# A change to a kernel

A Trainium2 kernel in raw Bass. Each change is traced through the code before it is run; then its result is given, and at the end why.

## The inputs

From the reference program:

~~~python
kernel_name = 'mk_dlrm_tower_d1_rec_r8_f79c23'
~~~

The reference program's inputs, by name, type and shape:

~~~text
r_dense_features: float32 [2048, 128]
ids: int32 [2048, 26]
tbl_0: float32 [1000, 128]
tbl_1: float32 [12500, 128]
tbl_2: float32 [1000, 128]
tbl_3: float32 [125000, 128]
tbl_4: float32 [1250, 128]
tbl_5: float32 [1000, 128]
tbl_6: float32 [12500, 128]
tbl_7: float32 [12500, 128]
tbl_8: float32 [1000, 128]
tbl_9: float32 [1250, 128]
tbl_10: float32 [1250, 128]
tbl_11: float32 [1000, 128]
tbl_12: float32 [1000, 128]
tbl_13: float32 [1250, 128]
tbl_14: float32 [12500, 128]
tbl_15: float32 [1000, 128]
tbl_16: float32 [12500, 128]
tbl_17: float32 [1000, 128]
tbl_18: float32 [12500, 128]
tbl_19: float32 [12500, 128]
tbl_20: float32 [1000, 128]
tbl_21: float32 [1000, 128]
tbl_22: float32 [1250, 128]
tbl_23: float32 [1000, 128]
tbl_24: float32 [1250, 128]
tbl_25: float32 [1000, 128]
W_top1: float32 [607, 512]
b_top1: float32 [512]
W_top2: float32 [512, 256]
b_top2: float32 [256]
W_top3: float32 [256, 1]
~~~

## The kernel

This version passes the check below.

~~~python
import numpy as np
import concourse.bass as bass
from concourse import mybir
from contextlib import ExitStack
BATCH, DIM, TABLES = 2048, 128, 26
VOCAB = [1000, 12500, 1000, 125000, 1250, 1000, 12500, 12500, 1000, 1250, 1250, 1000, 1000, 1250,
         12500, 1000, 12500, 1000, 12500, 12500, 1000, 1000, 1250, 1000, 1250, 1000]
FEATURES = TABLES + 1
PAIRS = FEATURES * (FEATURES - 1) // 2
HIDDEN1, HIDDEN2 = 512, 256
LOOKUPS = 9
LOOKED_UP = [t for t in range(TABLES) if VOCAB[t] == 1000][:LOOKUPS]
GATHERED = [t for t in range(TABLES) if t not in LOOKED_UP]
ORDER = [0] + [t + 1 for t in GATHERED] + [t + 1 for t in LOOKED_UP]
def pair_rows():
    rows = []
    for r in range(FEATURES):
        for s in range(r + 1, FEATURES):
            a, b = sorted((ORDER[r], ORDER[s]))
            rows.append(DIM + a * FEATURES - a * (a + 1) // 2 + (b - a - 1))
    return rows
def dlrm_tower(nc, dense, ids_gathered, ids_looked_up, tables, w1_dense, w1_pairs, b1, w2, b2, w3,
               out):
    fp32, fp32r = mybir.dt.float32, mybir.dt.float32r
    i32, u32 = mybir.dt.int32, mybir.dt.uint32
    ALU, ACT = mybir.AluOpType, mybir.ActivationFunctionType
    TILE, TILES = 128, 4
    BLOCK = TILE * TILES
    BLOCKS = BATCH // BLOCK
    NG = len(GATHERED)
    ROWED = NG + 1
    EMBED = [list(range(f, min(f + 4, ROWED))) for f in range(0, ROWED, 4)]
    bank_of = {f: e for e, features in enumerate(EMBED) for f in features}
    CHUNKS = 8
    TROWS = 1000 // CHUNKS
    SIDE = FEATURES - 1
    HALF = 16
    GRAMS = TILE // 4 // HALF * TILES
    KCH = [128, 128, PAIRS - 256, DIM]
    N1, N2 = HIDDEN1 // 128, HIDDEN2 // 128
    ONE_HOTS = 9
    assert LOOKUPS * CHUNKS % ONE_HOTS == 0
    EARLY = 2
    lookups = [("lookup", i, h) for i in range(LOOKUPS) for h in range(2)]
    early, halves = lookups[:2 * EARLY], lookups[2 * EARLY:]
    embeds = [("embed", t, e) for t in range(TILES - 2) for e in range(len(EMBED))]
    PARTS = ((3,), (0,), (1, 2))
    LAST = len(PARTS) - 1
    own = [[("layer1", 0, 0)], [("layer1", 1, 0)], [("z", 0), ("z", 1)], [("z", 2)],
           [("layer1", 0, 1)], [("layer1", 1, 1)], [("layer1", 0, 2)], [("layer1", 1, 2)],
           [("layer1", 2, p) for p in range(3)], [("layer1", 3, p) for p in range(3)], "E",
           [("layer2", 0)], [("layer2", 1)], "E", [("layer3",)], "E", "E", "E", "E", "E", "E"]
    TAIL = [("place", i) for i in range(EARLY)] + [("z", 3), ("pair", 1)] + halves[:1]
    spaces = own.count("E")
    for k, steps in enumerate(own):
        if steps == "E":
            n = len(embeds) // spaces
            spaces, steps, embeds = spaces - 1, embeds[:n], embeds[n:]
        TAIL += steps
        upto = -(-(k + 1) * len(halves) // len(own))
        if "E" in own[k + 1:k + 2]:
            upto += upto % 2
        TAIL += [s for s in halves[:upto] if s not in TAIL]
    assert len(TAIL) == len(set(TAIL))
    BODY = [("gram", 0), ("gram", 1), ("gram", 2)] + [("embed", 2, e) for e in range(len(EMBED))]
    BODY += [("gram", 3), ("gram", 4)] + early + [("embed", 3, e) for e in range(len(EMBED))]
    BODY += [("pair", 0), ("split", EARLY + 1)] + [("gram", n) for n in range(5, GRAMS)]
    EMB_USES = [s for s in TAIL + BODY if s[0] == "embed" or (s in halves and s[2] == 1)]
    MIX_USES = [("gram", n) for n in range(GRAMS)] + [s for s in TAIL if s[0] == "z"]
    MLP_USES = [("place", i) for i in range(EARLY)] + [("layer1", n) for n in range(N1)] + \
        [("layer2", n) for n in range(N2)] + [("layer3",), ("none",)]
    assert len(MLP_USES) % 2 == 0
    assert len(EMB_USES) % 3 == 0 and len(MIX_USES) % 3 == 0
    PAIR_TILES = [slice(0, TILES // 2), slice(TILES // 2, TILES)]
    PAIR_ACT = 11
    first_pair = [r * SIDE - r * (r - 1) // 2 for r in range(SIDE)]
    ctx = ExitStack()
    with ctx:
        def sb(name, shape, dt=fp32):
            return ctx.enter_context(nc.sbuf_tensor(name, shape, dt))
        def sem(name):
            return ctx.enter_context(nc.semaphore(name))
        def banks(name, n):
            return [ctx.enter_context(nc.psum_tensor(f"{name}{i}", [128, 512], fp32)) for i in range(n)]
        emb = sb("emb", [128, BLOCK, FEATURES])
        shared_at = nc.sbuf_base
        shared = sb("shared", [128, 2 * N1 * BLOCK])
        gram = nc.alloc_sbuf_tensor_at("gram", [128, SIDE, 128], fp32, offset=shared_at)
        h1h = nc.alloc_sbuf_tensor_at("h1h", [128, N1, BLOCK], fp32r, offset=shared_at)
        h1l = nc.alloc_sbuf_tensor_at("h1l", [128, N1, BLOCK], fp32r, offset=shared_at + N1 * BLOCK * 4)
        rows = sb("rows", [128, TILES, NG, DIM])
        dense_rows = sb("dense_rows", [128, TILES, DIM])
        shared_z_at = nc.sbuf_base
        shared_z = sb("shared_z", [128, TILES * SIDE * 32])
        turned = nc.alloc_sbuf_tensor_at("turned", [128, TILES, SIDE, 32], u32, offset=shared_z_at)
        zh = nc.alloc_sbuf_tensor_at("zh", [128, 3, BLOCK], fp32r, offset=shared_z_at)
        zl = nc.alloc_sbuf_tensor_at("zl", [128, 3, BLOCK], fp32r, offset=shared_z_at + 3 * BLOCK * 4)
        dense_h = sb("dense_h", [128, BLOCK], fp32r)
        dense_l = sb("dense_l", [128, BLOCK], fp32r)
        pairs = sb("pairs", [128, 4, PAIRS])
        gather_ids = sb("gather_ids", [128, TILES, NG], i32)
        w1h = sb("w1h", [128, 4, HIDDEN1], fp32r)
        w1l = sb("w1l", [128, 4, HIDDEN1], fp32r)
        w2h = sb("w2h", [128, N1, HIDDEN2], fp32r)
        w2l = sb("w2l", [128, N1, HIDDEN2], fp32r)
        w3_sb = sb("w3_sb", [128, N2])
        b1_sb = sb("b1_sb", [128, N1])
        b2_sb = sb("b2_sb", [128, N2])
        h1_full = sb("h1_full", [128, 2, BLOCK])
        table = sb("table", [128, 2, CHUNKS * DIM])
        table_h = sb("table_h", [128, 2, CHUNKS * DIM], fp32r)
        table_l = sb("table_l", [128, 2, CHUNKS * DIM], fp32r)
        lookup_ids = sb("lookup_ids", [128, 2, BLOCK], i32)
        one_hot = sb("one_hot", [128, ONE_HOTS, BLOCK], fp32r)
        row_number = sb("row_number", [128, CHUNKS])
        row_number_i = sb("row_number_i", [128, CHUNKS], i32)
        ident = sb("ident", [128, 128])
        y_rows = sb("y_rows", [128, TILE])
        h2 = pairs[:, :, :].rearrange("p j n -> p (j n)")[:, 0:N2 * BLOCK].rearrange("p (c n) -> p c n", c=N2)
        w1_stage = gram[:, 0:20, :].rearrange("p a b -> p (a b)").rearrange("p (c n) -> p c n", n=HIDDEN1)
        w2_stage = h1_full[:, :, :].rearrange("p a b -> p (a b)").rearrange("p (c n) -> p c n", n=HIDDEN2)
        emb_ps = banks("emb_ps", 3)
        mix_ps = banks("mix_ps", 3)
        mlp_ps = banks("mlp_ps", 2)
        weights_in = sem("weights_in")
        w1_sum = sem("w1_sum")
        w_high = sem("w_high")
        w_low = sem("w_low")
        zeroed = sem("zeroed")
        const_ready = sem("const_ready")
        ids_in = [sem(f"ids_in{t}") for t in range(TILES)]
        rows_in = [[sem(f"rows_in{t}_{e}") for e in range(len(EMBED))] for t in range(TILES)]
        gathering = sem("gathering")
        dense_in = sem("dense_in")
        table_in = [sem(f"table_in{s}") for s in range(2)]
        lids_in = [sem(f"lids_in{s}") for s in range(2)]
        table_high = sem("table_high")
        table_low = sem("table_low")
        hot_ready = sem("hot_ready")
        hot_used = sem("hot_used")
        emb_full = sem("emb_full")
        emb_copied = sem("emb_copied")
        mix_zeroed = sem("mix_zeroed")
        mix_full = sem("mix_full")
        mix_copied = sem("mix_copied")
        turn_done = sem("turn_done")
        pairs_done = sem("pairs_done")
        z_high = sem("z_high")
        mlp_full = sem("mlp_full")
        mlp_copied = sem("mlp_copied")
        h1_low = sem("h1_low")
        y_full = sem("y_full")
        y_out = sem("y_out")
        block = ctx.enter_context(nc.Block())
        def wait(engine, semaphore, count):
            if not (isinstance(count, int) and count <= 0):
                engine.wait_ge(semaphore, count)
        def lookup_no(b, i):
            return b * LOOKUPS + i
        def slot_uses(b, i):
            return b * len(range(i % 2, LOOKUPS, 2)) + i // 2 + 1
        def slot_before(b, i):
            return lookup_no(b, i - 2) if i >= 2 else lookup_no(b - 1, range(i, LOOKUPS, 2)[-1])
        def gathered_in(e):
            return len([f for f in EMBED[e] if f > 0])
        def hot_no(b, i, c):
            return lookup_no(b, i) * CHUNKS + c
        def hot_slot(i, c):
            return (i * CHUNKS + c) % ONE_HOTS
        def emb_no(b, use):
            return b * len(EMB_USES) + EMB_USES.index(use)
        def emb_bank(use):
            return emb_ps[EMB_USES.index(use) % 3]
        def mlp_bank(use):
            return mlp_ps[MLP_USES.index(use) % 2]
        def mlp_no(b, use):
            return (b if use[0] == "place" else b + 1) * len(MLP_USES) + MLP_USES.index(use)
        def mlp_done(b, use):
            return mlp_copied, mlp_no(b, use) + 3
        def mlp_before(b, use):
            return mlp_copied, mlp_no(b, use) + 1
        def mix_no(b, use):
            return b * len(MIX_USES) + MIX_USES.index(use)
        def mix_bank(use):
            return mix_ps[MIX_USES.index(use) % 3]
        def mix_done(b, use):
            return mix_copied, mix_no(b + 1, use) + 1
        def mix_before(b, use):
            n = MIX_USES.index(use) - 3
            return mix_done(b if n >= 0 else b - 1, MIX_USES[n])
        def run(steps, b, own, ahead):
            for what, *n in steps:
                if what in ahead and (isinstance(b, bass.RuntimeValue) or b < BLOCKS - 1):
                    ahead[what](b + 1, *n)
                if what in own and not (isinstance(b, int) and b < 0):
                    own[what](b, *n)
        def z_columns(ap):
            return ap.rearrange("p (t q j) -> p t j q", t=TILES, j=4)
        def z_no(b, c):
            return b * len(KCH) + [u[1] for u in TAIL if u[0] == "z"].index(c)
        def z_parts(c):
            if c == 3:
                return dense_h[:, :], dense_l[:, :]
            return zh[0:KCH[c], c, :], zl[0:KCH[c], c, :]
        @block.sync
        def _(sp):
            def load_ids(start, t):
                tile_ids = ids_gathered[t * TILE:, :]
                sp.dma_start(gather_ids[:, t, :], tile_ids[bass.ds(start, TILE), :]) \
                    .then_inc(ids_in[t], 16)
            def load_dense(start):
                sp.dma_start(dense_rows[:, :, :],
                             dense[bass.ds(start, BLOCK), :].rearrange("(t p) d -> p t d", p=TILE)) \
                    .then_inc(dense_in, 16)
            def load_lookup(b, start, i):
                wait(sp, table_low, slot_before(b, i) + 1)
                sp.dma_start(table[0:TROWS, i % 2, :],
                             tables[LOOKED_UP[i]].rearrange("(p c) d -> p (c d)", c=CHUNKS)) \
                    .then_inc(table_in[i % 2], 16)
                wait(sp, hot_ready, CHUNKS * (slot_before(b, i) + 1))
                sp.dma_start(lookup_ids[:, i % 2, :],
                             ids_looked_up[i:i + 1, bass.ds(start, BLOCK)].to_broadcast([128, BLOCK])) \
                    .then_inc(lids_in[i % 2], 16)
            load_ids(0, 0)
            load_lookup(0, 0, 0)
            load_ids(0, 1)
            load_lookup(0, 0, 1)
            for t in range(2, TILES):
                load_ids(0, t)
            load_dense(0)
            for i in range(2, 7):
                load_lookup(0, 0, i)
            sp.dma_start(w1_stage[:, 0, :], w1_pairs[0:128, :]).then_inc(weights_in, 16)
            sp.dma_start(w1_stage[:, 1, :], w1_pairs[128:256, :]).then_inc(weights_in, 16)
            sp.wait_ge(w1_sum, 1)
            sp.dma_start(w1_stage[0:KCH[2], 2, :], w1_pairs[256:PAIRS, :]).then_inc(weights_in, 16)
            sp.dma_start(w1_stage[:, 3, :], w1_dense[0:DIM, :]).then_inc(weights_in, 16)
            sp.dma_start(w1_stage[:, 4, :], w1_dense[DIM:2 * DIM, :]).then_inc(weights_in, 16)
            sp.dma_start(w2_stage, w2.rearrange("(c p) n -> p c n", p=128)).then_inc(weights_in, 16)
            sp.dma_start(w3_sb[:, :], w3).then_inc(weights_in, 16)
            sp.dma_start(b1_sb[:, :], b1).then_inc(weights_in, 16)
            sp.dma_start(b2_sb[:, :], b2).then_inc(weights_in, 16)
            for i in range(7, LOOKUPS):
                load_lookup(0, 0, i)
            with sp.Fori(0, BLOCKS - 1) as b:
                start = sp.snap((b + 1) * BLOCK)
                load_lookup(b + 1, start, 0)
                load_lookup(b + 1, start, 1)
                for t in range(TILES):
                    if t == TILES - 1:
                        load_lookup(b + 1, start, 2)
                        load_lookup(b + 1, start, 3)
                    sp.wait_ge(emb_full, (b * TILES + t + 1) * len(EMBED))
                    load_ids(start, t)
                for i in range(4, LOOKUPS):
                    load_lookup(b + 1, start, i)
                    if i == 5:
                        sp.wait_ge(mix_full, mix_no(b, ("z", 3)) + 1)
                        load_dense(start)
        @block.gpsimd
        def _(pool):
            pool.memset(ident[:, :], 0.0).then_inc(zeroed, 1)
            pool.iota(row_number_i[:, :], pattern=[[1, CHUNKS]], base=0, channel_multiplier=CHUNKS) \
                .then_inc(zeroed, 1)
            pool.wait_ge(zeroed, 2)
            pool.affine_select(out=ident[:, :], in_=ident[:, :], compare_op=ALU.not_equal, fill=1.0,
                               base=0, pattern=[[-1, 128]], channel_multiplier=1).then_inc(const_ready, 1)
            pool.tensor_copy(row_number[:, :], row_number_i[:, :]).then_inc(const_ready, 1)
            def gather(b, fresh=False):
                for t in range(TILES):
                    pool.wait_ge(ids_in[t], 16 * (b + 1))
                    if not fresh:
                        pool.wait_ge(emb_full, ((b - 1) * TILES + t + 1) * len(EMBED))
                        pool.sem_inc(gathering, 1)
                    for g in range(NG):
                        pool.indirect_dma_start(
                            out=rows[:, t, g, :], out_offset=None, in_=tables[GATHERED[g]],
                            in_offset=bass.IndirectOffsetOnAxis(ap=gather_ids[:, t, g:g + 1], axis=0),
                        ).then_inc(rows_in[t][bank_of[g + 1]], 16)
            gather(0, fresh=True)
            with pool.Fori(1, BLOCKS) as b:
                gather(b)
        @block.tensor
        def _(pe):
            def embed(b, t, e):
                if e == 0:
                    pe.wait_ge(dense_in, 16 * (b + 1))
                pe.wait_ge(rows_in[t][e], 16 * gathered_in(e) * (b + 1))
                wait(pe, emb_copied, emb_no(b, ("embed", t, e)) - 2)
                bank = emb_bank(("embed", t, e))
                for k, f in enumerate(EMBED[e]):
                    src = rows[:, t, f - 1, :] if f > 0 else dense_rows[:, t, :]
                    last = pe.transpose(bank[:, 128 * k:128 * k + 128], src, ident[:, :])
                last.then_inc(emb_full, 1)
            def lookup(b, i, h):
                if i < EARLY:
                    bank = mlp_bank(("place", i))
                else:
                    bank = emb_bank(("lookup", i, 1))
                if h == 0:
                    if i < EARLY:
                        pe.wait_ge(*mlp_before(b, ("place", i)))
                    else:
                        wait(pe, emb_copied, emb_no(b, ("lookup", i, 1)) - 2)
                    pe.wait_ge(table_low, lookup_no(b, i) + 1)
                for c in range(h * CHUNKS // 2, (h + 1) * CHUNKS // 2):
                    pe.wait_ge(hot_ready, hot_no(b, i, c) + 1)
                    hot = one_hot[0:TROWS, hot_slot(i, c), :]
                    cols = slice(DIM * c, DIM * c + DIM)
                    pe.matmul(bank[:, :], table_h[0:TROWS, i % 2, cols], hot,
                              start=(c == 0), stop=False)
                    last = pe.matmul(bank[:, :], table_l[0:TROWS, i % 2, cols], hot,
                                     start=False, stop=(c == CHUNKS - 1))
                    last.then_inc(hot_used, 1)
            def grams(b, n):
                if n % 2 == 0:
                    need = [u for u in EMB_USES if u[0] == "lookup" or u[1] == n // 2]
                    pe.wait_ge(emb_copied, emb_no(b, need[-1]) + 1)
                pe.wait_ge(*mix_before(b, ("gram", n)))
                bank = mix_bank(("gram", n))
                for q in range(HALF):
                    for j in range(4):
                        s = 4 * (n * HALF + q) + j
                        last = pe.matmul(bank[32 * j:32 * j + SIDE, SIDE * q:SIDE * q + SIDE],
                                         emb[:, s, 1:FEATURES], emb[:, s, 0:SIDE], start=True, stop=True)
                last.then_inc(mix_full, 1)
            def z(b, c):
                if c != 3:
                    pe.wait_ge(pairs_done, 2 * (b + 1))
                pe.wait_ge(*mix_before(b, ("z", c)))
                for t in range(TILES):
                    src = dense_rows[:, t, :] if c == 3 else pairs[:, t, 128 * c:128 * c + KCH[c]]
                    last = pe.transpose(mix_bank(("z", c))[0:KCH[c], 128 * t:128 * t + 128], src,
                                        ident[:, :])
                last.then_inc(mix_full, 1)
            def layer1(b, n, part):
                if part == 0:
                    pe.wait_ge(*mlp_before(b, ("layer1", n)))
                if n == 0 and part == 0:
                    pe.wait_ge(w_low, 2)
                for c in PARTS[part]:
                    k, cols = KCH[c], slice(128 * n, 128 * n + 128)
                    high, low = z_parts(c)
                    pe.wait_ge(z_high, z_no(b, c) + 1)
                    pe.matmul(mlp_bank(("layer1", n))[:, :], w1h[0:k, c, cols], high, start=(c == 3), stop=False)
                    pe.matmul(mlp_bank(("layer1", n))[:, :], w1l[0:k, c, cols], high, start=False, stop=False)
                    pe.wait_ge(*mix_done(b, ("z", c)))
                    last = pe.matmul(mlp_bank(("layer1", n))[:, :], w1h[0:k, c, cols], low,
                                     start=False, stop=(c == 2))
                if part == LAST:
                    last.then_inc(mlp_full, 1)
            def layer2(b, n):
                pe.wait_ge(*mlp_before(b, ("layer2", n)))
                for c in range(N1):
                    cols = slice(128 * n, 128 * n + 128)
                    pe.wait_ge(*mlp_done(b, ("layer1", c)))
                    pe.matmul(mlp_bank(("layer2", n))[:, :], w2h[:, c, cols], h1h[:, c, :], start=(c == 0), stop=False)
                    pe.matmul(mlp_bank(("layer2", n))[:, :], w2l[:, c, cols], h1h[:, c, :], start=False, stop=False)
                    pe.wait_ge(h1_low, b * N1 + c + 1)
                    last = pe.matmul(mlp_bank(("layer2", n))[:, :], w2h[:, c, cols], h1l[:, c, :],
                                     start=False, stop=(c == N1 - 1))
                last.then_inc(mlp_full, 1)
            def layer3(b):
                pe.wait_ge(*mlp_before(b, ("layer3",)))
                pe.wait_ge(*mlp_done(b, ("layer2", N2 - 1)))
                for c in range(N2):
                    for t in range(TILES):
                        last = pe.matmul(mlp_bank(("layer3",))[32 * t:32 * t + 1, 0:TILE], w3_sb[:, c:c + 1],
                                         h2[:, c, TILE * t:TILE * t + TILE], start=(c == 0), stop=(c == N2 - 1))
                last.then_inc(y_full, 1)
            def block_body(b):
                run(BODY, b, {"gram": grams, "embed": embed}, {"lookup": lookup})
                run(TAIL, b, {"z": z, "layer1": layer1, "layer2": layer2, "layer3": layer3}, ahead)
            ahead = {"lookup": lookup, "embed": embed}
            pe.wait_ge(const_ready, 2)
            run(BODY, -1, {}, {"lookup": lookup})
            run(TAIL, -1, {}, ahead)
            pe.wait_ge(mix_zeroed, 3)
            with pe.Fori(0, BLOCKS - 1) as b:
                block_body(b)
            block_body(BLOCKS - 1)
        @block.scalar
        def _(act):
            def embed(b, t, e):
                act.wait_ge(emb_full, (b * TILES + t) * len(EMBED) + e + 1)
                k = len(EMBED[e])
                act.activation(emb[:, t * TILE:(t + 1) * TILE, EMBED[e][0]:EMBED[e][0] + k],
                               emb_bank(("embed", t, e))[:, 0:128 * k].rearrange("p (k s) -> p s k", k=k),
                               ACT.Copy).then_inc(emb_copied, 1)
            def split_high(b, i):
                act.wait_ge(table_in[i % 2], 16 * slot_uses(b, i))
                wait(act, hot_used, CHUNKS * (slot_before(b, i) + 1))
                act.activation(table_h[0:TROWS, i % 2, :], table[0:TROWS, i % 2, :], ACT.Copy) \
                    .then_inc(table_high, 1)
            def lookup(b, i, h):
                if h == 1 and i >= EARLY:
                    act.wait_ge(hot_used, CHUNKS * (lookup_no(b, i) + 1))
                    act.activation(emb[:, :, ROWED + i], emb_bank(("lookup", i, 1))[:, :], ACT.Copy) \
                        .then_inc(emb_copied, 1)
                if h == 0 and 0 < i < LOOKUPS - 1 and i != EARLY:
                    split_high(b, i + 1)
            def place(b, i):
                wait(act, mix_full, mix_no(b - 1, ("gram", GRAMS - 1)) + 1)
                act.wait_ge(hot_used, CHUNKS * (lookup_no(b, i) + 1))
                act.activation(emb[:, :, ROWED + i], mlp_bank(("place", i))[:, :], ACT.Copy) \
                    .then_inc(mlp_copied, 1)
            def pair(b, k):
                act.wait_ge(turn_done, TILES * b + PAIR_TILES[k].stop)
                for r in range(SIDE if k == 0 else PAIR_ACT):
                    last = act.activation(pairs[:, PAIR_TILES[k], first_pair[r]:first_pair[r] + SIDE - r],
                                          turned[:, PAIR_TILES[k], r, r:SIDE].bitcast(fp32), ACT.Copy)
                if k == 1:
                    last.then_inc(pairs_done, 1)
            def z(b, c):
                act.wait_ge(mix_full, mix_no(b, ("z", c)) + 1)
                high, src = z_parts(c)[0], mix_bank(("z", c))[0:KCH[c], :]
                if c == 3:
                    high, src = high.rearrange("p (t j q) -> p t j q", t=TILES, j=4), z_columns(src)
                else:
                    act.wait_ge(pairs_done, 2 * (b + 1))
                act.activation(high, src, ACT.Copy).then_inc(z_high, 1)
            def layer1(b, n, part):
                if part == LAST:
                    act.wait_ge(mlp_full, b * (N1 + N2) + n + 1)
                    if n >= 2:
                        act.wait_ge(h1_low, b * N1 + n - 1)
                    act.activation(h1_full[:, n % 2, :], mlp_bank(("layer1", n))[:, :], ACT.Relu,
                                   bias=b1_sb[:, n:n + 1])
                    act.activation(h1h[:, n, :], mlp_bank(("layer1", n))[:, :], ACT.Relu,
                                   bias=b1_sb[:, n:n + 1]).then_inc(mlp_copied, 1)
            def layer2(b, n):
                act.wait_ge(mlp_full, b * (N1 + N2) + N1 + n + 1)
                act.activation(h2[:, n, :], mlp_bank(("layer2", n))[:, :], ACT.Relu,
                               bias=b2_sb[:, n:n + 1]).then_inc(mlp_copied, 1)
            def layer3(b):
                act.wait_ge(y_full, b + 1)
                act.wait_ge(y_out, 16 * (b + 1))
                act.activation(y_rows[:, :].rearrange("o (q j) -> o j q", j=4),
                               mlp_bank(("layer3",))[:, 0:TILE].rearrange("o (j q) -> o j q", j=4),
                               ACT.Copy).then_inc(mlp_copied, 2)
                act.wait_ge(*mlp_done(b, ("layer3",)))
                act.dma_start(out[bass.ds(b * BLOCK, BLOCK), :].rearrange("(t s) o -> t (s o)", t=TILES),
                              y_rows[0:128:32, :]).then_inc(y_out, 16)
            def block_body(b):
                if not isinstance(b, int):
                    split_high(b + 1, 0)
                    split_high(b + 1, 1)
                run(BODY, b, {"embed": embed, "pair": pair}, {"lookup": lookup, "split": split_high})
                if isinstance(b, int):
                    act.wait_ge(*mlp_done(b - 1, ("layer3",)))
                    act.sem_inc(mlp_copied, EARLY)
                run(TAIL, b, {"pair": pair, "z": z, "layer1": layer1, "layer2": layer2, "layer3": layer3},
                    ahead)
            ahead = {"place": place, "lookup": lookup, "embed": embed}
            act.sem_inc(mlp_copied, len(MLP_USES))
            act.sem_inc(y_out, 16)
            split_high(0, 0)
            split_high(0, 1)
            run(BODY, -1, {}, {"lookup": lookup, "split": split_high})
            run(TAIL, -1, {}, ahead)
            act.wait_ge(w1_sum, 2)
            act.activation(w1h[:, :, :], w1_stage[:, 0:4, :], ACT.Copy).then_inc(w_high, 1)
            act.activation(w2h[:, :, :], w2_stage, ACT.Copy).then_inc(w_high, 1)
            with act.Fori(0, BLOCKS - 1) as b:
                block_body(b)
            block_body(BLOCKS - 1)
            act.wait_ge(y_out, 16 * (BLOCKS + 1))
        @block.vector
        def _(dve):
            def split_low(b, i):
                dve.wait_ge(table_high, lookup_no(b, i) + 1)
                wait(dve, hot_used, CHUNKS * (slot_before(b, i) + 1))
                dve.tensor_tensor(table_l[0:TROWS, i % 2, :], table[0:TROWS, i % 2, :],
                                  table_h[0:TROWS, i % 2, :].bitcast(fp32), ALU.subtract) \
                    .then_inc(table_low, 1)
            def hots(b, i, h):
                if h == 0:
                    dve.wait_ge(lids_in[i % 2], 16 * slot_uses(b, i))
                for c in range(h * CHUNKS // 2, (h + 1) * CHUNKS // 2):
                    wait(dve, hot_used, hot_no(b, i, c) + 1 - ONE_HOTS)
                    dve.tensor_scalar(one_hot[0:TROWS, hot_slot(i, c), :], lookup_ids[0:TROWS, i % 2, :],
                                      row_number[0:TROWS, c:c + 1], None, ALU.is_equal) \
                        .then_inc(hot_ready, 1)
            def lookup(b, i, h):
                if i + 1 < LOOKUPS:
                    hots(b, i + 1, h)
                if h == 0 and EARLY < i < LOOKUPS - 1:
                    split_low(b, i + 1)
            def grams(b, n):
                dve.wait_ge(mix_full, mix_no(b, ("gram", n)) + 1)
                dve.tensor_copy(gram[:, :, HALF * n:HALF * n + HALF].rearrange("p r q -> p q r"),
                                mix_bank(("gram", n))[:, 0:SIDE * HALF].rearrange("p (q r) -> p q r", r=SIDE)) \
                    .then_inc(mix_copied, 1)
            def turn(b, t):
                dve.wait_ge(*mix_done(b, ("gram", 2 * t + 1)))
                dve.transpose(turned[:, t, :, :], gram[:, :, 32 * t:32 * t + 32].bitcast(u32)) \
                    .then_inc(turn_done, 1)
            def pair(b, k):
                dve.wait_ge(turn_done, TILES * (b + 1))
                for r in range(PAIR_ACT, SIDE):
                    last = dve.tensor_copy(pairs[:, PAIR_TILES[k], first_pair[r]:first_pair[r] + SIDE - r],
                                           turned[:, PAIR_TILES[k], r, r:SIDE].bitcast(fp32))
                last.then_inc(pairs_done, 1)
            def z(b, c):
                dve.wait_ge(z_high, z_no(b, c) + 1)
                (high, low), src = z_parts(c), mix_bank(("z", c))[0:KCH[c], :]
                high = high.bitcast(fp32)
                if c == 3:
                    low, high = (x.rearrange("p (t j q) -> p t j q", t=TILES, j=4) for x in (low, high))
                    src = z_columns(src)
                dve.tensor_tensor(low, src, high, ALU.subtract).then_inc(mix_copied, 1)
            def layer1(b, n, part):
                if part == LAST:
                    dve.wait_ge(*mlp_done(b, ("layer1", n)))
                    dve.tensor_tensor(h1l[:, n, :], h1_full[:, n % 2, :], h1h[:, n, :].bitcast(fp32),
                                      ALU.subtract).then_inc(h1_low, 1)
            def block_body(b):
                for n in range(GRAMS):
                    grams(b, n)
                    if not isinstance(b, int):
                        for step, *m in begin[n]:
                            step(b + 1, *m)
                    if n % 2 == 1:
                        turn(b, n // 2)
                run(TAIL, b, {"pair": pair, "z": z, "layer1": layer1}, {"lookup": lookup})
            begin = [[(split_low, 0), (hots, 0, 0)], [(split_low, 1), (hots, 0, 1)], [], [],
                     [(hots, 1, 0), (hots, 1, 1), (hots, 2, 0), (split_low, 2), (hots, 2, 1)],
                     [], [(split_low, 3)], []]
            dve.memset(w1_stage[:, 2, :], 0.0).then_inc(w1_sum, 1)
            for bank in mix_ps:
                dve.memset(bank[:, :], 0.0).then_inc(mix_zeroed, 1)
            dve.sem_inc(mix_copied, len(MIX_USES))
            dve.wait_ge(const_ready, 2)
            for steps in begin:
                for step, *m in steps:
                    step(0, *m)
            run(TAIL, -1, {}, {"lookup": lookup})
            dve.wait_ge(weights_in, 16 * 9)
            dve.tensor_tensor(w1_stage[:, 3, :], w1_stage[:, 3, :], w1_stage[:, 4, :], ALU.add) \
                .then_inc(w1_sum, 1)
            dve.wait_ge(w_high, 2)
            dve.tensor_tensor(w1l[:, :, :], w1_stage[:, 0:4, :], w1h[:, :, :].bitcast(fp32), ALU.subtract) \
                .then_inc(w_low, 1)
            dve.tensor_tensor(w2l[:, :, :], w2_stage, w2h[:, :, :].bitcast(fp32), ALU.subtract) \
                .then_inc(w_low, 1)
            dve.wait_ge(w_low, 2)
            with dve.Fori(0, BLOCKS - 1) as b:
                block_body(b)
            block_body(BLOCKS - 1)
def kernel(**inputs):
    import concourse.bacc as bacc
    from concourse.bass_utils import run_bass_kernel_spmd
    ids = np.asarray(inputs["ids"])
    w1 = np.asarray(inputs["W_top1"])
    arrays = {
        "dense": np.ascontiguousarray(inputs["r_dense_features"]),
        "ids_gathered": np.ascontiguousarray(ids[:, GATHERED]),
        "ids_looked_up": np.ascontiguousarray(ids[:, LOOKED_UP].T),
        "w1_dense": np.ascontiguousarray(np.concatenate([w1[:DIM], w1[DIM + PAIRS:]])),
        "w1_pairs": np.ascontiguousarray(w1[pair_rows()]),
        "b1": np.ascontiguousarray(np.asarray(inputs["b_top1"]).reshape(-1, 128).T),
        "w2": np.ascontiguousarray(inputs["W_top2"]),
        "b2": np.ascontiguousarray(np.asarray(inputs["b_top2"]).reshape(-1, 128).T),
        "w3": np.ascontiguousarray(np.asarray(inputs["W_top3"]).reshape(-1, 128).T),
    }
    for t in range(TABLES):
        arrays[f"table{t}"] = np.ascontiguousarray(inputs[f"tbl_{t}"])
    nc = bacc.Bacc("TRN2", target_bir_lowering=False, num_devices=1)
    ap = {name: nc.dram_tensor(name, a.shape, mybir.dt.from_np(a.dtype), kind="ExternalInput").ap()
          for name, a in arrays.items()}
    out = nc.dram_tensor("y", (BATCH, 1), mybir.dt.float32, kind="ExternalOutput").ap()
    dlrm_tower(nc, ap["dense"], ap["ids_gathered"], ap["ids_looked_up"],
               [ap[f"table{t}"] for t in range(TABLES)], ap["w1_dense"], ap["w1_pairs"],
               ap["b1"], ap["w2"], ap["b2"], ap["w3"], out)
    return run_bass_kernel_spmd(nc, [arrays], core_ids=[0]).results[0]["y"]
~~~

## The check

Each version is built for the chip and then run in the instruction-level simulator with its race detector on. The run must end, and the outputs must be finite and agree with the reference within bounds. A version can fail by a data race, a semaphore race, a deadlock, NaN or inf, wrong values, a read of memory that it has not written, or a refusal by the build. The simulator fills memory that was never written with NaN and refuses most reads of bytes that still belong to an earlier tile.

## Change 1, to the kernel above

~~~diff
--- before.py
+++ after.py
@@ -50,7 +50,7 @@
            [("layer1", 0, 1)], [("layer1", 1, 1)], [("layer1", 0, 2)], [("layer1", 1, 2)],
            [("layer1", 2, p) for p in range(3)], [("layer1", 3, p) for p in range(3)], "E",
            [("layer2", 0)], [("layer2", 1)], "E", [("layer3",)], "E", "E", "E", "E", "E", "E"]
-    TAIL = [("place", i) for i in range(EARLY)] + [("z", 3), ("pair", 1)] + halves[:1]
+    TAIL = [("place", i) for i in range(EARLY)] + [("pair", 1)] + halves[:1]
     spaces = own.count("E")
     for k, steps in enumerate(own):
         if steps == "E":
@@ -64,9 +64,9 @@
     assert len(TAIL) == len(set(TAIL))
     BODY = [("gram", 0), ("gram", 1), ("gram", 2)] + [("embed", 2, e) for e in range(len(EMBED))]
     BODY += [("gram", 3), ("gram", 4)] + early + [("embed", 3, e) for e in range(len(EMBED))]
-    BODY += [("pair", 0), ("split", EARLY + 1)] + [("gram", n) for n in range(5, GRAMS)]
+    BODY += [("dense",), ("pair", 0), ("split", EARLY + 1)] + [("gram", n) for n in range(5, GRAMS)]
     EMB_USES = [s for s in TAIL + BODY if s[0] == "embed" or (s in halves and s[2] == 1)]
-    MIX_USES = [("gram", n) for n in range(GRAMS)] + [s for s in TAIL if s[0] == "z"]
+    MIX_USES = [("gram", n) for n in range(GRAMS)] + [s for s in TAIL if s[0] == "z"] + [("none",)]
     MLP_USES = [("place", i) for i in range(EARLY)] + [("layer1", n) for n in range(N1)] + \
         [("layer2", n) for n in range(N2)] + [("layer3",), ("none",)]
     assert len(MLP_USES) % 2 == 0
@@ -145,6 +145,8 @@
         mix_copied = sem("mix_copied")
         turn_done = sem("turn_done")
         pairs_done = sem("pairs_done")
+        dense_high = sem("dense_high")
+        dense_low = sem("dense_low")
         z_high = sem("z_high")
         mlp_full = sem("mlp_full")
         mlp_copied = sem("mlp_copied")
@@ -194,10 +196,16 @@
                     ahead[what](b + 1, *n)
                 if what in own and not (isinstance(b, int) and b < 0):
                     own[what](b, *n)
-        def z_columns(ap):
-            return ap.rearrange("p (t q j) -> p t j q", t=TILES, j=4)
+        def dense_columns():
+            return emb[:, :, 0].rearrange("p (t q j) -> p t j q", t=TILES, j=4)
+        def as_dense(ap):
+            return ap.rearrange("p (t j q) -> p t j q", t=TILES, j=4)
         def z_no(b, c):
-            return b * len(KCH) + [u[1] for u in TAIL if u[0] == "z"].index(c)
+            return b * 3 + [u[1] for u in TAIL if u[0] == "z"].index(c)
+        def input_done(b, c):
+            if c == 3:
+                return (dense_high, b + 1), (dense_low, b + 1)
+            return (z_high, z_no(b, c) + 1), mix_done(b, ("z", c))
         def z_parts(c):
             if c == 3:
                 return dense_h[:, :], dense_l[:, :]
@@ -255,7 +263,7 @@
                 for i in range(4, LOOKUPS):
                     load_lookup(b + 1, start, i)
                     if i == 5:
-                        sp.wait_ge(mix_full, mix_no(b, ("z", 3)) + 1)
+                        sp.wait_ge(emb_full, (b + 1) * TILES * len(EMBED))
                         load_dense(start)
         @block.gpsimd
         def _(pool):
@@ -325,14 +333,12 @@
                                          emb[:, s, 1:FEATURES], emb[:, s, 0:SIDE], start=True, stop=True)
                 last.then_inc(mix_full, 1)
             def z(b, c):
-                if c != 3:
-                    pe.wait_ge(pairs_done, 2 * (b + 1))
+                pe.wait_ge(pairs_done, 2 * (b + 1))
                 pe.wait_ge(*mix_before(b, ("z", c)))
                 for t in range(TILES):
-                    src = dense_rows[:, t, :] if c == 3 else pairs[:, t, 128 * c:128 * c + KCH[c]]
-                    last = pe.transpose(mix_bank(("z", c))[0:KCH[c], 128 * t:128 * t + 128], src,
-                                        ident[:, :])
-                last.then_inc(mix_full, 1)
+                    last = pe.transpose(mix_bank(("z", c))[0:KCH[c], 128 * t:128 * t + 128],
+                                        pairs[:, t, 128 * c:128 * c + KCH[c]], ident[:, :])
+                last.then_inc(mix_full, 2 if c == 2 else 1)
             def layer1(b, n, part):
                 if part == 0:
                     pe.wait_ge(*mlp_before(b, ("layer1", n)))
@@ -341,10 +347,11 @@
                 for c in PARTS[part]:
                     k, cols = KCH[c], slice(128 * n, 128 * n + 128)
                     high, low = z_parts(c)
-                    pe.wait_ge(z_high, z_no(b, c) + 1)
+                    high_done, low_done = input_done(b, c)
+                    pe.wait_ge(*high_done)
                     pe.matmul(mlp_bank(("layer1", n))[:, :], w1h[0:k, c, cols], high, start=(c == 3), stop=False)
                     pe.matmul(mlp_bank(("layer1", n))[:, :], w1l[0:k, c, cols], high, start=False, stop=False)
-                    pe.wait_ge(*mix_done(b, ("z", c)))
+                    pe.wait_ge(*low_done)
                     last = pe.matmul(mlp_bank(("layer1", n))[:, :], w1h[0:k, c, cols], low,
                                      start=False, stop=(c == 2))
                 if part == LAST:
@@ -383,6 +390,8 @@
         def _(act):
             def embed(b, t, e):
                 act.wait_ge(emb_full, (b * TILES + t) * len(EMBED) + e + 1)
+                if (t, e) == (0, 0):
+                    wait(act, dense_low, b)
                 k = len(EMBED[e])
                 act.activation(emb[:, t * TILE:(t + 1) * TILE, EMBED[e][0]:EMBED[e][0] + k],
                                emb_bank(("embed", t, e))[:, 0:128 * k].rearrange("p (k s) -> p s k", k=k),
@@ -413,12 +422,11 @@
                     last.then_inc(pairs_done, 1)
             def z(b, c):
                 act.wait_ge(mix_full, mix_no(b, ("z", c)) + 1)
-                high, src = z_parts(c)[0], mix_bank(("z", c))[0:KCH[c], :]
-                if c == 3:
-                    high, src = high.rearrange("p (t j q) -> p t j q", t=TILES, j=4), z_columns(src)
-                else:
-                    act.wait_ge(pairs_done, 2 * (b + 1))
-                act.activation(high, src, ACT.Copy).then_inc(z_high, 1)
+                act.wait_ge(pairs_done, 2 * (b + 1))
+                act.activation(z_parts(c)[0], mix_bank(("z", c))[0:KCH[c], :], ACT.Copy).then_inc(z_high, 1)
+            def dense_part(b):
+                act.wait_ge(emb_copied, emb_no(b, ("embed", TILES - 1, 0)) + 1)
+                act.activation(as_dense(dense_h[:, :]), dense_columns(), ACT.Copy).then_inc(dense_high, 1)
             def layer1(b, n, part):
                 if part == LAST:
                     act.wait_ge(mlp_full, b * (N1 + N2) + n + 1)
@@ -445,7 +453,7 @@
                 if not isinstance(b, int):
                     split_high(b + 1, 0)
                     split_high(b + 1, 1)
-                run(BODY, b, {"embed": embed, "pair": pair}, {"lookup": lookup, "split": split_high})
+                run(BODY, b, {"embed": embed, "dense": dense_part, "pair": pair}, {"lookup": lookup, "split": split_high})
                 if isinstance(b, int):
                     act.wait_ge(*mlp_done(b - 1, ("layer3",)))
                     act.sem_inc(mlp_copied, EARLY)
@@ -504,11 +512,12 @@
             def z(b, c):
                 dve.wait_ge(z_high, z_no(b, c) + 1)
                 (high, low), src = z_parts(c), mix_bank(("z", c))[0:KCH[c], :]
-                high = high.bitcast(fp32)
-                if c == 3:
-                    low, high = (x.rearrange("p (t j q) -> p t j q", t=TILES, j=4) for x in (low, high))
-                    src = z_columns(src)
-                dve.tensor_tensor(low, src, high, ALU.subtract).then_inc(mix_copied, 1)
+                dve.tensor_tensor(low, src, high.bitcast(fp32), ALU.subtract) \
+                    .then_inc(mix_copied, 2 if c == 2 else 1)
+            def dense_part(b):
+                dve.wait_ge(dense_high, b + 1)
+                dve.tensor_tensor(as_dense(dense_l[:, :]), dense_columns(), as_dense(dense_h[:, :]).bitcast(fp32),
+                                  ALU.subtract).then_inc(dense_low, 1)
             def layer1(b, n, part):
                 if part == LAST:
                     dve.wait_ge(*mlp_done(b, ("layer1", n)))
@@ -516,6 +525,8 @@
                                       ALU.subtract).then_inc(h1_low, 1)
             def block_body(b):
                 for n in range(GRAMS):
+                    if n == 6:
+                        dense_part(b)
                     grams(b, n)
                     if not isinstance(b, int):
                         for step, *m in begin[n]:
~~~

### Trace

1. The diff, in order.
- `TAIL` loses `("z", 3)`, and `BODY` gains `("dense",)` after the tile 3 embeds.
- `MIX_USES` gains `("none",)`, which touches the three `mix_ps` banks, `mix_full` and `mix_copied`.
- Semaphores `dense_high` and `dense_low` are new.
- Helpers: `dense_columns` views `emb[:, :, 0]`, `as_dense` views `dense_h`/`dense_l`, `z_no` uses factor 3, and `input_done` picks the waits for layer 1.
- sync: `load_dense` now waits on `emb_full`.
- tensor: `z` transposes only `pairs`; its last use adds 2 to `mix_full`. `layer1` waits through `input_done`.
- scalar: `embed` (0,0) waits `dense_low`; `z` is simplified; `dense_part` is new.
- vector: `z` is simplified and adds 2 for c=2; `dense_part` runs before `grams(b, 6)`.

2. Length of the rotation. GRAMS = 128//4//16*4 = 8. `MIX_USES` is 8 grams + z0, z1, z2 + none = 12, as before, and 12 % 3 = 0. Per block `mix_full` rises 8+1+1+2 = 12, and `mix_copied` the same, with the initial `sem_inc(mix_copied, 12)`. `EMB_USES` filters on `s[0] == "embed"` or membership in `halves`; `("dense",)` fails both without being indexed at 2. Counts agree.

3. Does each bank wait cover its last real user?
- z0 is index 8, bank 2, behind gram 5 (bank 2). z1 is index 9, bank 0, behind gram 6. z2 is index 10, bank 1, behind gram 7.
- In the next block, b=1: gram 0 (bank 0) takes `MIX_USES[-3]` = z1, count 12+9+1 = 22. Initial 12, 8 grams, z0 and z1 give 22.
- gram 1 waits 23; z2's copy moves 22 to 24, so it passes only after z2.
- gram 2 waits 24, after z2, and its bank's last user z0 is older.
- Middle block b=2 shifts each by 12, and the last block b=3 likewise.

The double increments come from the sole incrementing engine on each semaphore, so no second source can meet a wait.

4. `z_no`: z order in `TAIL` is 0, 1, 2. `z_high` gets 3 per block; for b=1, c=0 the wait is 4, after the three of block 0. The last wait, b=3, c=2, is 12. It matches.

5. Who writes `emb[:, :, 0]` before the scalar `dense_part(b)`? `EMBED[0] = [0,1,2,3]`, so `embed(b, t, 0)` writes feature 0 for tile t. Tiles 0 and 1 come in the previous TAIL (or the run at -1), tiles 2 and 3 in this BODY. `act.wait_ge(emb_copied, emb_no(b, ("embed", TILES - 1, 0)) + 1)` counts up to tile 3's group 0, and only the scalar engine increments `emb_copied`, in order. With a same-engine read after write a wait or an explicit drain is needed, and a covering wait is present.

6. Is the content the same? `emb` has dims on partitions and samples on the free axis, and feature 0 is the PE transpose of `dense_rows[:, t, :]`, what bank z3 used to hold. The old view was `p (t q j) -> p t j q` of the bank; `dense_columns` is the same split with element steps 3456, 27, 108. Destination `p (t j q) -> p t j q` is unchanged. Three free dims, fp32 SBUF source, all operands starting at partition 0: the Trainium skill's hang over inputs in different quadrants does not arise. `as_dense(...).bitcast(fp32)` keeps the element size, like the bitcast of strided `gram[:, :, 32 * t:32 * t + 32]`.

7. Low part. Vector waits `dense_high >= b + 1`, whose producer started after the `emb_copied` wait, so both `emb` and `dense_h` are ready. PE layer 1 with c=3 waits `dense_high >= b+1` and `dense_low >= b+1`. b=0: 1 and 1; b=3: 4 and 4. Part 0 is `(3,)`, so `start=(c == 3)` still opens each group.

8. Can `dense_h` be overwritten while layer 1 of b-1 still reads it? The old protection was `mix_full` for z3. Now scalar `embed(b, 3, 0)` waits `emb_full` set by PE `embed(b, 3, 0)`, issued after every layer 1 matmul of b-1. The Trainium skill's tensor engine page states matmuls start and complete in program order. `dense_l` follows through `dense_high`.

9. Can `embed(b+1, 0, 0)` overwrite feature 0 while vector reads it? It is the first embed in TAIL and does `wait(act, dense_low, b)` with argument b+1, so `dense_low >= b+1`, reached by `dense_part(b)`. At the -1 run the argument is int 0, and the wait is skipped with nothing to protect. Tiles 1 to 3 follow it on the same engine. The scalar engine's own earlier read is ordered through the same chain.

10. Question: may `place(b+1, 0)` write `emb[:, :, 18]` during vector's read of `emb[:, :, 0]`? It waits only gram 7 on PE, which needs gram 4's copy, so the two are unordered. The bytes differ: offset 72 against 0 in each 108-byte sample. Only a detector that used bounding ranges would object; yet the passing code lets scalar and vector write interleaved columns of `pairs[:, 2:4, ...]` in `pair(b, 1)` with no order between them, which such a detector would flag. The late embeds of tile 3 (features 4 up) are disjoint in the same way.

11. Reload of `dense_rows`. Its only readers are now `embed(b, t, 0)`. sync waits `emb_full >= 20(b+1)`; tile 3's last group of block b makes exactly 20(b+1). PE's `dense_in >= 16(b+1)` waits for block b precede that, so the next DMA's increments cannot fill them. For block b+1, PE waits `16(b+2)` in TAIL, with sync's load depending only on BODY work and lookups 4 and 5, ordered as before.

12. Cycle test. Vector stops before gram 6 for scalar's dense step. Scalar reaches it after `embed(b, 3, 4)`, which needs PE embeds placed before gram 5 on PE. Vector has already copied gram 5, so PE has passed them. The early lookups need `begin[0..4]`, done by vector before n=6. Scalar's `split_high(b+1, 2)` needs lookup 0 of b+1, also early. `pair(b, 0)`, with its `turn_done` wait, stands after dense. For block 3, both `dense_part` calls still run. No cycle.

13. Waits that left with z3. Scalar `pair(b, 1)` writes `pairs`, aliased by `h2`; the `emb_full` wait of BODY already places PE past layer 3 of b-1. Vector `pair` stands behind `mix_full` of gram 7. `zh` over `turned`: scalar z keeps `pairs_done >= 2(b+1)`. `h1h` over `gram` stays behind those same z steps. `place` keeps its gram 7 wait. Rows 26 to 31 of each quadrant hold zeros or finite leftovers and are never selected from `turned`.

14. No SBUF or PSUM is added, and two semaphores fit within the 256 on the core, of which some are reserved. No fault was found. The riskiest new access is vector's read of `emb[:, :, 0]` against the next block's embed, closed by `wait(act, dense_low, b)`; the residual doubt is the interleaved bytes of step 10. The forecast is a pass.

Verdict before the run: it passes the check (chance of passing: 91 in 100).

### Result

The version passed the check.

## Why change 1 passed

A near version deadlocked:

~~~text
DeadlockException: Deadlock detected!
simulate(): machine quiescent with 11 timeline(s) still parked — deadlock:
  Core 0: PE waits for DVE, DVE waits for PE.
  The program has branches, so an instruction said to be still to come may never run.
  Core 0: PE is stuck at I-1500 (Matmult, kernel.py:318): hot_ready (Sem138) is 152 and must be >= 153. DVE I-3887 (TensorScalarPtr, kernel.py:489) adds 1 on each pass of its loop, and DVE is stuck in that loop at I-3950; 71 more instructions would add to it.
[cut]
~~~

From that version to this one:

~~~diff
--- before.py
+++ after.py
@@ -339,5 +339,5 @@
                     last = pe.transpose(mix_bank(("z", c))[0:KCH[c], 128 * t:128 * t + 128],
                                         pairs[:, t, 128 * c:128 * c + KCH[c]], ident[:, :])
-                last.then_inc(mix_full, 1)
+                last.then_inc(mix_full, 2 if c == 2 else 1)
             def layer1(b, n, part):
                 if part == 0:
~~~

The easiest place to break was the padded rotation. Removing `("z", 3)` leaves 11 real uses. `[("none",)]` keeps `len(MIX_USES)` at 12, so `mix_no` advances 12 a block and both semaphores must too. `last.then_inc(mix_full, 2 if c == 2 else 1)` gives 8+1+1+2 = 12, and vector's `.then_inc(mix_copied, 2 if c == 2 else 1)` matches it.

The near version adds 1, so `mix_full` is 11 after block 0. In block 1 it reaches 16 after gram 4, while vector's `grams(1, 4)` waits for 12+4+1 = 17. Only gram 5 could supply that, and PE has the early lookups first. There `hot_no(2, 1, 0) + 1` = 19*8+1 = 153, the value in the message. Those masks come from `(hots, 1, 0)` in `begin[4]`, behind that vector wait. This closes the cycle. The message prints PE's half; vector's exact wait is cut, so 17 against 16 is a derivation from the code.

The dense data stays right because scalar waits on `emb_copied` for tile 3's group 0, vector waits on `dense_high`, and `wait(act, dense_low, b)` holds back the next overwrite of feature 0.

The deciding rule comes from the code: a producer must advance its semaphore by the count that its consumers' formula assumes.

On a chip. No chip run of this version is shown, and a pass in the simulator leaves that open.

The trace in hindsight. The forecast was right. Step 2 decided it by counting 12 against 12; steps 3 to 9 rightly closed the banks and the dense data.

Step 10 is false in "It waits only gram 7 on PE": `place` also waits `hot_used` for `CHUNKS * (lookup_no(b, i) + 1)`. That wait is met by BODY lookups and does not order vector's read, so its finding stands.

Step 11 is false in "depending only on BODY work and lookups 4 and 5": the load of lookup 5 first waits for all `hot_ready` counts of lookup 3, which vector makes in TAIL's lookup 2 steps. Those stand before the first `"E"` group, so no cycle follows.

The pass settles step 10's doubt: interleaved bytes raised no race in this detector.

To carry over. When a use is removed from a rotation and replaced by an empty entry, recount each semaphore's increments per block against the formula's stride, on the producing and the copying engine alike, and run the second block by hand.
